# A change to a kernel

A Trainium2 kernel in raw Bass. Each change is traced through the code before it is run; then its result is given, and at the end why.

## The inputs

From the reference program:

~~~python
kernel_name = 'mk_metaformer_d1_conv_nchw128_r2_b13d08'
~~~

The reference program's inputs, by name, type and shape:

~~~text
x: float32 [4, 64, 128, 128]
L0_conv_Wq: float32 [64, 64]
L0_conv_bq: float32 [64]
L0_conv_Wkv: float32 [64, 128]
L0_conv_bkv: float32 [128]
L0_conv_rel_bias: float32 [225, 4]
L0_conv_Wproj: float32 [64, 64]
L0_conv_bproj: float32 [64]
L0_ffn_router_w: float32 [64, 8]
L0_ffn_router_b: float32 [8]
L0_ffn_expert_w: float32 [8, 64, 64]
L0_ffn_expert_b: float32 [8, 64]
~~~

## The kernel

This version passes the check below. Parts that the changes do not touch are left out, as marked.

~~~python
from collections import namedtuple
from contextlib import ExitStack
import numpy as np
import concourse.bass as bass
from concourse import mybir
F32 = mybir.dt.float32
BF16 = mybir.dt.bfloat16
ALU = mybir.AluOpType
ACT = mybir.ActivationFunctionType
AX = mybir.AxisListType
BATCH, C, H, W = 4, 64, 128, 128
P = 128
HEADS, DH = 4, 16
WS = 8
NTOK = WS * WS
STRIPS = C // 4
PAIRS = 8
UNITS = PAIRS // 2
BANK = 512
EXPERTS = 8
MIXES = EXPERTS
ON_POOL = (2, 6)
ON_DVE = tuple(u for u in range(MIXES) if u not in ON_POOL)
TG = 4
ROWS = 8
GROUPS = C // 4
RING = 4
RSTD_CUTS = (0, 21, 42, 64, 85, 107, 128)
RSTD_PARTS = len(RSTD_CUTS) - 1
CHUNK = 32
PARTS = 3
GROWS = 4 * 2 * EXPERTS
STAGES = ("project", "attend", "output", "route", "mix")
LN_C_EPS, LN_T_EPS = 1e-6, 1e-5
Work = namedtuple("Work", "batch take sums up power", defaults=(None, None, None, None, None))
class Sem:
    def __init__(self, sem, per=1, primed=0):
        self.sem, self.per, self.primed = sem, per, primed
    def at(self, n, k=0):
        return n * self.per + (k + self.primed)
def build(nc, x, wqkv, qkvb, kmask, kbias, wproj, wrout, brout, wexp, bexp, relb, ident, sel, rank, bproj, out):
    ctx = ExitStack()
    with ctx:
        def sb(name, shape, dt=F32):
            return ctx.enter_context(nc.sbuf_tensor(name, shape, dt))
        def sem(name, per=1, primed=0):
            s = Sem(ctx.enter_context(nc.semaphore(name)), per, primed)
            primed_sems.extend([s] * primed)
            return s
        primed_sems = []
        w_qkv = sb("w_qkv", [P, 2, 3, C])
        b_qkv = sb("b_qkv", [P, 3])
        q_bias = sb("q_bias", [P, 1])
        k_mask = sb("k_mask", [P, HEADS])
        k_bias = sb("k_bias", [P, HEADS])
        w_proj = sb("w_proj", [P, 2, C])
        b_proj = sb("b_proj", [C + 1, BANK])
        b_proj_part = sb("b_proj_part", [C + 1, BANK], BF16)
# ... lines 59 to 62 left out
        w_exp = sb("w_exp", [P, MIXES // 2, C])
        b_exp = sb("b_exp", [GROWS, P])
        b_exp_part = sb("b_exp_part", [P, PARTS, P], BF16)
        rel = sb("rel", [P, HEADS * NTOK])
        idn = sb("idn", [P, P])
        idn16 = sb("idn16", [P, P], BF16)
        gate_sel = sb("gate_sel", [GROWS, MIXES, P])
# ... lines 70 to 75 left out
        sums = sb("sums", [P, H, GROUPS // 2])
        sums2 = sb("sums2", [P, H, GROUPS // 2])
        st = sb("st", [P, 5, H])
        rstd = sb("rstd", [P, 2, H])
        m_rstd = sb("m_rstd", [P, 2, H])
        xn = sb("xn", [P, 4, H])
        q_bd = sb("q_bd", [P, 2, PAIRS, 2 * NTOK])
        k_m = sb("k_m", [P, 2, PAIRS, HEADS, NTOK])
        v_t = sb("v_t", [P, UNITS, 2, NTOK])
        v_bd = sb("v_bd", [P, 2, UNITS, 2, HEADS, 2 * DH])
        ones_bd = sb("ones_bd", [P, 2 * DH])
        prob = sb("prob", [P, UNITS, HEADS, 2, NTOK])
        mx = sb("mx", [P, UNITS, 2 * HEADS])
# ... lines 89 to 105 left out
        t_g = sb("t_g", [P, TG, BANK])
        g_copy = sb("g_copy", [P, 2, BANK])
        y_out = sb("y_out", [P, 4, W])
        bank = [ctx.enter_context(nc.psum_tensor(f"bank{i}", [P, BANK], F32)) for i in range(8)]
        B_S = bank[0:2]
        B_T = bank[2]
        B_O = bank[3]
        B_E = bank[4]
        B_P = bank[5]
        B_G = bank[6]
        B_Y = bank[7]
        idn_loaded = ctx.enter_context(nc.semaphore("idn_loaded"))
        loads = ctx.enter_context(nc.semaphore("weights_loaded"))
        x_loaded = [Sem(ctx.enter_context(nc.semaphore(f"x_loaded{r}"))) for r in range(RING)]
        passed = ctx.enter_context(nc.semaphore("passed"))
        stored = ctx.enter_context(nc.semaphore("stored"))
        set_pool = sem("set_pool")
# ... lines 123 to 125 left out
        xt_ready = sem("xt_ready", primed=1)
# ... lines 127 to 132 left out
        mr_ready = sem("mr_ready")
        xn_ready = sem("xn_ready", 2)
        qkv_done = sem("qkv_done", 3, primed=1)
        q_ready = sem("q_ready", 4)
        k_ready = sem("k_ready", HEADS)
        v_ready = sem("v_ready")
        vrow_done = sem("vrow_done")
        vbd_ready = sem("vbd_ready", 2)
        s_done = sem("s_done", UNITS)
        s_biased = sem("s_biased", UNITS)
        mx_ready = sem("mx_ready", UNITS)
        s_shifted = sem("s_shifted", UNITS)
        p_ready = sem("p_ready", UNITS)
        pt_done = sem("pt_done", UNITS)
# ... lines 147 to 177 left out
        recip_rows = nc.dram_tensor("recip_rows", [2 * HEADS, BANK], F32).ap()
# ... lines 179 to 181 left out
        ALL_LOADED = 16 * len(consts)
        block = ctx.enter_context(nc.Block())
        def turned(ap):
            return ap.rearrange("p (a v l) -> p v a l", v=PAIRS, l=4)
# ... lines 186 to 214 left out
        def stages(on):
            return tuple(stage in on for stage in STAGES)
# ... lines 217 to 253 left out
            def slot(j, p, work, on):
                projecting, attending, outputting, routing_on, mixing = stages(on)
                if outputting:
                    cut_sums(j - 1)
                if outputting:
                    spread_reciprocals(j - 1)
                if routing_on:
                    spread_tokens(j - 2, p)
                if work.take:
                    t, r = work.take
                    load(work.batch * GROUPS + t * RING + RING, 2 * r, 2)
                if mixing:
                    store(j - 3)
# ... lines 267 to 272 left out
        def _(pe):
            mm, tr = nc.tensor.matmul, nc.tensor.transpose
            pe.wait_ge(idn_loaded, 16)
            def take(batch, t, r, m, g=None):
                n = 2 * r + m
                dst = B_T if g is not None or m == 0 else B_S[0]
                pe.wait_ge(x_loaded[n].sem, (batch * (GROUPS // RING) + t + 1) * 16)
                if g is None:
                    pe.wait_ge(xt_ready.sem, xt_ready.at(t * RING, max(n - 1, 0)))
                else:
                    pe.wait_ge(pt_ready.sem, pt_ready.at(g, 2 * m + 1))
                for c in range(4):
                    last = tr(dst[:, c * H:(c + 1) * H], x_in[:, n, c, :], idn[:, :])
                last.then_inc(x_turned.sem, 1)
            def project(g, i):
                if i == 1:
# ... lines 289 to 291 left out
                    elif not (isinstance(g, int) and g == 0):
                        pe.wait_ge(sum_copied.sem, sum_copied.at(g - 1))
                elif i == 0:
                    pe.wait_ge(k_ready.sem, k_ready.at(g, HEADS))
                else:
                    pe.wait_ge(q_ready.sem, q_ready.at(g, 4))
                for half in range(2):
                    for ab in range(2):
                        src = xn[:, :, :].rearrange("p c (hh n ab l) -> p (c hh) n ab l", hh=2, n=2, ab=2)[:, :, :, ab, :]
                        last = mm(B_P[C * ab:C * ab + C, 256 * half:256 * half + 256], w_qkv[:, half, i, :], src,
                                  start=True, stop=True, skip_group_check=True)
                last.then_inc(qkv_done.sem, 1)
            def turn_values(g, attending):
                pe.wait_ge(v_ready.sem, v_ready.at(g, 1))
                if attending:
                    pe.wait_ge(pt_ready.sem, pt_ready.at(g - 1, 4))
                for i in range(UNITS):
                    last = tr(B_T[:, i * P:(i + 1) * P], v_t[:, i, :, :].rearrange("p n t -> p (n t)"), idn[:, :])
                last.then_inc(vrow_done.sem, 1)
            def scores(g, p, i):
                if i == 0:
                    pe.wait_ge(q_ready.sem, q_ready.at(g, 4))
                    pe.wait_ge(k_ready.sem, k_ready.at(g, HEADS))
                if i >= 2:
                    pe.wait_ge(s_biased.sem, s_biased.at(g, i - 1))
                elif not (isinstance(g, int) and g == 0):
                    pe.wait_ge(s_biased.sem, s_biased.at(g - 1, i + 3))
                for n in range(2):
                    w = UNITS * n + i
                    last = mm(B_S[i % 2][:, n * 256:(n + 1) * 256], q_bd[:, p, w, :], k_m[:, p, w, :, :].rearrange("p h k -> p (h k)"),
                              start=True, stop=True, skip_group_check=True)
                last.then_inc(s_done.sem, 1)
            def turn_probs(g, i, work):
                pe.wait_ge(p_ready.sem, p_ready.at(g, i + 1))
                if i == 0:
                    pe.wait_ge(vbd_ready.sem, vbd_ready.at(g, 2))
                elif i in (1, 3) and work.take:
                    t, r = work.take
                    pe.wait_ge(xt_ready.sem, xt_ready.at(work.batch * GROUPS + t * RING, 2 * r + i // 2 + 1))
                else:
                    pe.wait_ge(pt_ready.sem, pt_ready.at(g, i))
                for h in range(HEADS):
                    last = tr(B_T[:, h * P:(h + 1) * P], prob[:, i, h].rearrange("p n k -> p (n k)"), idn[:, :])
                last.then_inc(pt_done.sem, 1)
# ... lines 336 to 406 left out
            def experts(g, pair):
# ... lines 408 to 413 left out
                for a in range(2):
                    mm(B_Y[C * a:C * a + C, :], w_exp[:, pair, :], t_g[:, (2 * pair + a) % TG, :], start=False,
                       stop=(pair == MIXES // 2 - 1), skip_group_check=True).then_inc(y_done.sem, 1)
            def slot(j, p, work, on):
                projecting, attending, outputting, routing_on, mixing = stages(on)
                if isinstance(j, int) and j == 0:
                    pe.wait_ge(set_dve.sem, SET_DVE)
                if attending:
                    scores(j, p, 2)
                if outputting:
                    values(j - 1, 1 - p)
                    prob_sums(j - 1)
# ... lines 426 to 435 left out
                    turn_tokens(j - 2)
                if work.take:
                    take(work.batch, *work.take, 0, j)
                if attending:
                    scores(j, p, 3)
                    turn_probs(j, 1, work)
                if mixing:
                    gates(j - 3, 1)
                if routing_on:
                    logits(j - 2)
                if mixing:
                    gates(j - 3, 2)
                if projecting:
                    project(j + 1, 0)
# ... lines 450 to 473 left out
                    experts(j - 3, 2)
                if projecting:
                    turn_values(j + 1, attending)
                    scores(j + 1, 1 - p, 1)
                if mixing:
                    experts(j - 3, 3)
            def weights(batch):
                pe.wait_ge(loads, ALL_LOADED)
                pe.wait_ge(set_pool.sem, SET_POOL)
            def first_take(batch, t, r):
                for m in range(2):
                    take(batch, t, r, m)
            pipeline(pe, slot, first_take, weights, lambda batch: None)
        @block.scalar
        def _(act):
            A = nc.scalar.activation
            def take(batch, t, r, m, src):
                n = batch * GROUPS + t * RING
                plane = (n % (2 * GROUPS)) * 4
                dst = xt[:, bass.ds(plane + (2 * r + m) * 4, 4), :]
                act.wait_ge(x_turned.sem, x_turned.at(n, 2 * r + m + 1))
                act.sem_inc(passed, 1)
                A(dst, src[:, :].rearrange("p (c h) -> p c h", c=4), ACT.Copy).then_inc(xt_ready.sem, 1)
            def square_planes(batch, t, r, m):
                n = batch * GROUPS + t * RING
                plane = (n % (2 * GROUPS)) * 4
                act.wait_ge(xt_ready.sem, xt_ready.at(n, 2 * r + m + 1))
                act.wait_ge(part_sums.sem, part_sums.at(n + 2 * r))
                act.sem_inc(passed, 1)
                A(x_sq[:, m], xt[:, bass.ds(plane + (2 * r + m) * 4, 4), :], ACT.Square).then_inc(sq_ready.sem, 1)
            def first_take(batch, t, r):
                for m in range(2):
                    take(batch, t, r, m, (B_T, B_S[0])[m])
                for m in range(2):
                    square_planes(batch, t, r, m)
            def first_root(batch):
                act.wait_ge(loads, ALL_LOADED)
                A(q_bias[:, :], b_qkv[:, 0:1], ACT.Copy, scale=float(DH) ** -0.5).then_inc(set_act.sem, 1)
                act.wait_ge(set_act.sem, 1)
                act.wait_ge(set_pool.sem, SET_POOL)
                act.wait_ge(stat.sem, stat.at(batch, 6))
                A(rstd[:, 1, :], st[:, 4, :], ACT.Sqrt).then_inc(root_ready.sem, 1)
            def copy_q(g, p):
                act.wait_ge(qkv_done.sem, qkv_done.at(g, 2))
                for ab in range(2):
                    rows = slice(C * ab, C * ab + C)
                    for half in range(2):
                        A(q_bd[rows, p, :, ab * NTOK:(ab + 1) * NTOK].rearrange("p v (r l a) -> p v r l a", a=2, l=4)[
                            :, :, :, :, half],
                          turned(B_P[rows, 256 * half:256 * half + 256]), ACT.Identity, bias=q_bias[rows, :],
                          scale=float(DH) ** -0.5).then_inc(q_ready.sem, 1)
            def copy_k(g, p, heads):
                act.wait_ge(qkv_done.sem, qkv_done.at(g, 1))
                for h in heads:
                    A(k_m[:, p, :, h, :].rearrange("p v (a l) -> p v a l", l=4), turned(B_P[:, :]), ACT.Identity,
                      bias=k_bias[:, h:h + 1], scale=k_mask[:, h:h + 1]).then_inc(k_ready.sem, 1)
            def copy_v(g):
                act.wait_ge(qkv_done.sem, qkv_done.at(g, 3))
                A(v_t[:, :, :, :].rearrange("p i n (a l) -> p n i a l", l=4),
                  B_P[:, :].rearrange("p (a n i l) -> p n i a l", n=2, i=UNITS, l=4), ACT.Identity,
                  bias=b_qkv[:, 2:3]).then_inc(v_ready.sem, 1)
            def spread_values(g, p):
                act.wait_ge(vrow_done.sem, vrow_done.at(g, 1))
                for n in range(2):
                    rows, cols = slice(C * n, C * n + C), slice(DH * n, DH * n + DH)
                    A(v_bd[rows, p].rearrange("p i b h c -> p (i b h) c")[:, :, cols],
                      B_T[rows, :].rearrange("p (s c) -> p s c", c=DH), ACT.Copy).then_inc(vbd_ready.sem, 1)
            def exps(g, i):
                act.wait_ge(s_shifted.sem, s_shifted.at(g, i + 1))
                A(prob[:, i], prob[:, i], ACT.Exp).then_inc(p_ready.sem, 1)
            def copy_probs(g, i):
                act.wait_ge(pt_done.sem, pt_done.at(g, i + 1))
                A(prob_t[:, i].rearrange("p h q -> p (h q)"), B_T[:, :], ACT.Copy).then_inc(pt_ready.sem, 1)
            def copy_sums(g):
                act.wait_ge(sum_done.sem, sum_done.at(g, 1))
                A(sum_b[:, :], B_P[:, :], ACT.Copy).then_inc(sum_copied.sem, 1)
# ... lines 550 to 552 left out
            def copy_tokens(g):
                act.wait_ge(tt_done.sem, tt_done.at(g, 1))
                act.wait_ge(t_spread.sem, t_spread.at(g))
                A(t_rout[:, :], B_E[:, :], ACT.Copy).then_inc(tt_ready.sem, 1)
            def gate_exp(g):
                act.wait_ge(route.sem, route.at(g, ROUTE_GAP))
                A(rs[:, 3, :], rs[:, 2, :], ACT.Exp).then_inc(e_ready.sem, 1)
                act.wait_ge(e_ready.sem, e_ready.at(g, 1))
                A(rs[:, 4, :], rs[:, 3, :], ACT.Copy, bias=1.0).then_inc(e_ready.sem, 1)
            def copy_turned_gates(g):
                act.wait_ge(gt_done.sem, gt_done.at(g, 1))
                A(g_t[0:GROWS, :], B_G[:, :].bitcast(BF16)[0:GROWS, 0:BANK], ACT.Copy).then_inc(gt_ready.sem, 1)
            def copy_gates(g, u):
                act.wait_ge(gate_done.sem, gate_done.at(g, u + 1))
                A(g_copy[:, ON_POOL.index(u) % 2, :], B_G[:, :], ACT.Copy).then_inc(g_copied.sem, 1)
            def copy_result(g):
                act.wait_ge(y_done.sem, y_done.at(g, MIXES))
                act.wait_ge(stored, g * 32 + 1)
                A(y_out[:, :, :].rearrange("p k w -> p (k w)"), B_Y[:, :], ACT.Copy).then_inc(y_ready.sem, 1)
            def slot(j, p, work, on):
                projecting, attending, outputting, routing_on, mixing = stages(on)
                if attending:
                    exps(j, 0)
                if routing_on:
                    square(j - 2)
                if outputting:
                    copy_sums(j - 1)
                if attending:
                    copy_probs(j, 0)
                if mixing:
                    copy_turned_gates(j - 3)
                if attending:
                    exps(j, 1)
                if projecting:
                    copy_k(j + 1, 1 - p, (0, 1))
                if routing_on:
                    copy_tokens(j - 2)
                if work.take:
                    take(work.batch, *work.take, 0, B_T)
                if projecting:
                    copy_k(j + 1, 1 - p, (2, 3))
                if attending:
                    copy_probs(j, 1)
                    exps(j, 2)
                if mixing:
                    copy_gates(j - 3, 2)
                if projecting:
                    copy_q(j + 1, 1 - p)
                if attending:
                    exps(j, 3)
                    copy_probs(j, 2)
                if work.take:
                    square_planes(work.batch, *work.take, 0)
                if routing_on:
                    gate_exp(j - 2)
                if work.take:
                    take(work.batch, *work.take, 1, B_T)
                if projecting:
                    copy_v(j + 1)
                if mixing:
                    copy_gates(j - 3, 6)
                if attending:
                    copy_probs(j, 3)
                if work.take:
                    square_planes(work.batch, *work.take, 1)
                if projecting:
                    spread_values(j + 1, 1 - p)
                if mixing:
                    copy_result(j - 3)
            pipeline(act, slot, first_take, first_root, lambda batch: None)
        @block.vector
        def _(dve):
            V = nc.vector
# ... lines 626 to 688 left out
            def first_deviations():
# ... lines 690 to 694 left out
                dve.wait_ge(newton.sem, 2)
                V.tensor_tensor(half, half, r_std, ALU.mult).then_inc(newton.sem, 1)
                dve.wait_ge(newton.sem, 3)
                V.tensor_scalar(half, half, -0.5, 1.5, ALU.mult, ALU.add).then_inc(newton.sem, 1)
                dve.wait_ge(newton.sem, 4)
                V.tensor_tensor(r_std, r_std, half, ALU.mult).then_inc(rstd_ready.sem, RSTD_PARTS)
            def first_statistics(batch):
                statistics(batch)
                first_deviations()
                prepare_weights()
            def bias_and_max(g, i):
                dve.wait_ge(s_done.sem, s_done.at(g, i + 1))
                V.tensor_tensor(
                    prob[:, i].rearrange("p h n k -> p n h k"),
                    B_S[i % 2][:, :].rearrange("p (n h k) -> p n h k", n=2, h=HEADS),
                    rel[:, :].rearrange("p (h k) -> p h k", h=HEADS).unsqueeze(1).broadcast_to([P, 2, HEADS, NTOK]),
                    ALU.add).then_inc(s_biased.sem, 1)
                dve.wait_ge(s_biased.sem, s_biased.at(g, i + 1))
                V.tensor_reduce(mx[:, i, :], prob[:, i].rearrange("p h n k -> p (h n) k"), AX.X,
                                ALU.max).then_inc(mx_ready.sem, 1)
            def reciprocals(g):
                dve.wait_ge(sum_cut.sem, sum_cut.at(g, 16))
# ... lines 717 to 744 left out
            def routing(g, first_step, last_step):
                logits, lg, lead, hot, rest, gates = (
                    B_E[:, n * ROUTE_AT:(n + 1) * ROUTE_AT].rearrange("p (r e) -> p r e", e=EXPERTS) for n in range(6))
                by_pair = [t.rearrange("p (k a) e -> p k (a e)", a=2) for t in (gates, hot)]
                first = first_hot[:, :, :]
                top, gap, e, share, rank = (rs[:, n, :] for n in (0, 2, 3, 4, 5))
                for step in range(first_step, last_step + 1):
                    if step == 0:
                        dve.wait_ge(logits_done.sem, logits_done.at(g, 1))
                        V.tensor_tensor(lg, logits, b_rout[:, :, :], ALU.add).then_inc(route.sem, 1)
                        continue
                    dve.wait_ge(route.sem, route.at(g, step))
                    if step == 1:
                        V.tensor_reduce(top, lg, AX.X, ALU.max).then_inc(route.sem, 1)
                    elif step == 2:
                        V.tensor_tensor(lead, lg, over_experts(top), ALU.subtract).then_inc(route.sem, 1)
                    elif step == 3:
                        V.scalar_tensor_tensor(out=hot, in0=lead, scalar=0.0, in1=e_rank[:, :, :], op0=ALU.is_equal,
                                               op1=ALU.mult).then_inc(route.sem, 1)
                    elif step == 4:
                        V.tensor_reduce(rank, hot, AX.X, ALU.max).then_inc(route.sem, 1)
                    elif step == 5:
                        V.tensor_tensor(first, hot, over_experts(rank), ALU.is_equal).then_inc(route.sem, 1)
                    elif step == 6:
                        V.scalar_tensor_tensor(out=rest, in0=first, scalar=-3.0e38, in1=lead, op0=ALU.mult,
                                               op1=ALU.add).then_inc(route.sem, 1)
                    elif step == 7:
                        V.tensor_reduce(gap, rest, AX.X, ALU.max).then_inc(route.sem, 1)
                    elif step == 8:
                        V.tensor_tensor(lead, rest, over_experts(gap), ALU.subtract).then_inc(route.sem, 1)
                    elif step == 9:
                        V.scalar_tensor_tensor(out=hot, in0=lead, scalar=0.0, in1=e_rank[:, :, :], op0=ALU.is_equal,
                                               op1=ALU.mult).then_inc(route.sem, 1)
                    elif step == 10:
                        V.tensor_reduce(rank, hot, AX.X, ALU.max).then_inc(route.sem, 1)
                    elif step == 11:
                        V.tensor_tensor(lead, hot, over_experts(rank), ALU.is_equal).then_inc(route.sem, 1)
                    elif step == 12:
                        dve.wait_ge(e_ready.sem, e_ready.at(g, 1))
                        V.tensor_tensor(rest, lead, over_experts(e), ALU.mult).then_inc(route.sem, 1)
                    elif step == 13:
                        dve.wait_ge(e_ready.sem, e_ready.at(g, 2))
                        V.reciprocal(share, share).then_inc(route.sem, 1)
                    elif step == 14:
                        V.tensor_tensor(hot, rest, first, ALU.add).then_inc(route.sem, 1)
                    elif step == 15:
                        V.tensor_tensor(gates, hot, over_experts(share), ALU.mult).then_inc(route.sem, 1)
                    elif step == 16:
                        V.tensor_copy(g3[:, :, 0, :], by_pair[0]).then_inc(route.sem, 1)
                    elif step == 17:
                        V.tensor_tensor(by_pair[1], by_pair[0], g3[:, :, 0, :], ALU.subtract).then_inc(route.sem, 1)
                    elif step == 18:
                        V.tensor_copy(g3[:, :, 1, :], by_pair[1]).then_inc(route.sem, 1)
                    elif step == 19:
                        V.tensor_tensor(g3[:, :, 2, :], by_pair[1], g3[:, :, 1, :], ALU.subtract).then_inc(route.sem, 1)
            def gate(g, p, u):
                dve.wait_ge(gate_done.sem, gate_done.at(g, u + 1))
                if u == 0:
                    dve.wait_ge(t_spread.sem, t_spread.at(g, 64))
                dve.wait_ge(y_done.sem, y_done.at(g, max(u - TG + 1, 0)))
                V.tensor_tensor(t_g[:, u % TG, :], t_t[:, p, u % 2, :], B_G[:, :], ALU.mult).then_inc(tg_dve.sem, 1)
            def slot(j, p, work, on):
                projecting, attending, outputting, routing_on, mixing = stages(on)
                if attending:
                    bias_and_max(j, 1)
                if routing_on:
                    token_variance(j - 2)
                if attending:
                    bias_and_max(j, 2)
                if work.sums:
                    sum_planes(work.batch, *work.sums)
                if mixing:
                    gate(j - 3, 1 - p, 0)
                if outputting:
                    reciprocals(j - 1)
                if work.sums:
                    sum_squares(work.batch, *work.sums)
                if mixing:
                    gate(j - 3, 1 - p, 1)
                if attending:
                    bias_and_max(j, 3)
                if routing_on:
                    routing(j - 2, 0, 4)
                if mixing:
                    gate(j - 3, 1 - p, 3)
                if routing_on:
                    routing(j - 2, 5, 8)
                if mixing:
                    gate(j - 3, 1 - p, 4)
                if outputting:
                    normalise(j - 1)
                if mixing:
                    gate(j - 3, 1 - p, 5)
                if projecting:
                    bias_and_max(j + 1, 0)
                if routing_on:
                    routing(j - 2, 9, 13)
                if work.up:
                    statistics(work.batch)
                if outputting:
                    add_input(j - 1, 1 - p)
                if mixing:
                    gate(j - 3, 1 - p, 7)
                if outputting:
                    token_mean(j - 1, 1 - p)
                if routing_on:
                    routing(j - 2, 14, 19)
            pipeline(dve, slot, first_sums, first_statistics, lambda batch: None)
        @block.gpsimd
        def _(pool):
            G = nc.gpsimd
            G.memset(mhalf[:, :], -0.5).then_inc(set_pool.sem, 1)
            pool.wait_ge(set_pool.sem, 1)
            for p in range(2):
                G.memset(q_bd[:, p], 0.0).then_inc(set_pool.sem, 1)
                pool.wait_ge(set_pool.sem, 2 + p)
            pool.wait_ge(set_pool.sem, SET_POOL)
            def scaled_means(batch):
                par = batch % 2
                pool.wait_ge(rstd_ready.sem, rstd_ready.at(batch, RSTD_PARTS))
                G.tensor_tensor(m_rstd[:, bass.ds(par, 1), :].rearrange("p o h -> p (o h)"), st[:, 2, :],
                                rstd[:, bass.ds(par, 1), :].rearrange("p o h -> p (o h)"),
                                ALU.mult).then_inc(mr_ready.sem, 1)
                pool.wait_ge(mr_ready.sem, mr_ready.at(batch, 1))
                pool.sem_inc(passed, 1)
            def inverse_deviation(batch, part):
# ... lines 871 to 875 left out
            def normalise_input(g):
                par = (g % (2 * STRIPS)) // STRIPS
                pool.wait_ge(qkv_done.sem, qkv_done.at(g))
                pool.sem_inc(passed, 1)
                G.tensor_tensor(xn[:, :, :], xt[:, bass.ds((g % (2 * STRIPS)) * 4, 4), :],
                                rstd[:, bass.ds(par, 1), :].broadcast_to([P, 4, H]), ALU.mult).then_inc(xn_ready.sem, 1)
                pool.wait_ge(xn_ready.sem, xn_ready.at(g, 1))
                G.tensor_tensor(xn[:, :, :], xn[:, :, :], m_rstd[:, bass.ds(par, 1), :].broadcast_to([P, 4, H]),
                                ALU.subtract).then_inc(xn_ready.sem, 1)
            def shift(g, i):
                pool.wait_ge(mx_ready.sem, mx_ready.at(g, i + 1))
                sc = prob[:, i].rearrange("p h n k -> p (h n) k")
                G.tensor_tensor(sc, sc, mx[:, i, :].unsqueeze(2).broadcast_to([P, 2 * HEADS, NTOK]),
                                ALU.subtract).then_inc(s_shifted.sem, 1)
            def over_c(v):
                return v.unsqueeze(2).broadcast_to([P, ROWS, C])
            def centre_tokens(g, p):
                pool.wait_ge(lsum.sem, lsum.at(g, 2))
                G.tensor_tensor(xc[:, :, :], x2[:, p], over_c(ln[:, 1, :]), ALU.subtract).then_inc(xc_ready.sem, 1)
            def scale_tokens(g):
                pool.wait_ge(lvar.sem, lvar.at(g, 2))
                G.tensor_tensor(ln[:, 3, :], ln[:, 2, :], mhalf[:, 0:ROWS], ALU.pow).then_inc(lrstd.sem, 1)
                pool.wait_ge(lrstd.sem, lrstd.at(g, 1))
                G.tensor_tensor(t_n[:, :, :], xc[:, :, :], over_c(ln[:, 3, :]), ALU.mult).then_inc(t_ready.sem, 1)
            def gate(g, p, u):
                n = ON_POOL.index(u)
                pool.wait_ge(g_copied.sem, g_copied.at(g, n + 1))
                if n == 0:
                    pool.wait_ge(t_spread.sem, t_spread.at(g, 64))
                pool.wait_ge(y_done.sem, y_done.at(g, max(u - TG + 1, 0)))
                G.tensor_tensor(t_g[:, u % TG, :], t_t[:, p, u % 2, :], g_copy[:, n % 2, :],
                                ALU.mult).then_inc(tg_pool.sem, 1)
            def slot(j, p, work, on):
                projecting, attending, outputting, routing_on, mixing = stages(on)
                if attending:
                    shift(j, 1)
                if routing_on:
                    scale_tokens(j - 2)
                if attending:
                    shift(j, 2)
                if work.power is not None:
                    inverse_deviation(work.batch, work.power)
                if attending:
                    shift(j, 3)
                if mixing:
                    gate(j - 3, 1 - p, 2)
                if work.power is not None:
                    inverse_deviation(work.batch, work.power + 1)
                if work.power == RSTD_PARTS - 2:
                    scaled_means(work.batch)
                if projecting and not (isinstance(j, int) and j == LAST - 1):
                    normalise_input(j + 2)
                if mixing:
                    gate(j - 3, 1 - p, 6)
                if projecting:
                    shift(j + 1, 0)
                if outputting:
                    centre_tokens(j - 1, 1 - p)
            def first_means(batch):
                scaled_means(batch)
                normalise_input(0)
            pipeline(pool, slot, lambda batch, t, r: None, lambda batch: None, first_means)
SET_DVE = 15 + 2 + 3 * PARTS - 1
PART_ROWS = (0, 32, 64)
SET_POOL = 3
LAST = BATCH * STRIPS - 1
ROUTE_GAP = 8
ROUTE_AT = 64
LN_AT = 448
def rel_index():
    m = np.arange(NTOK)
    r, c = m // 4 % 8, 2 * (m % 4) + m // 32
    return (m[:, None] // WS - r[None, :] + WS - 1) * (2 * WS - 1) + m[:, None] % WS - c[None, :] + WS - 1
_SHAPE = (BATCH, C, H, W)
def kernel(x, L0_conv_Wq, L0_conv_bq, L0_conv_Wkv, L0_conv_bkv, L0_conv_rel_bias, L0_conv_Wproj, L0_conv_bproj,
# ... lines 951 to 967 left out
        bexp[:PARTS, g, :, g, :] = a["eb"]
        for e in range(EXPERTS):
            sel[:PARTS, g, e, e // 2 * 2 + g, e % 2, :] = 1.0
    kmask = np.zeros((2, HEADS, DH, HEADS), f)
    kbias = np.zeros((2, HEADS, DH, HEADS), f)
    for h in range(HEADS):
        kmask[:, h, :, h] = 1.0
        kbias[:, h, :, h] = a["bkv"][:C].reshape(HEADS, DH)[h]
    wproj = np.zeros((HEADS, 2, DH, 2, C), f)
    for n in range(2):
        wproj[:, n, :, n, :] = a["wp"].reshape(HEADS, DH, C)
    relb = a["rel"][rel_index()].transpose(0, 2, 1).reshape(NTOK, HEADS * NTOK)
    arrays = {
        "x": a["x"],
        "wqkv": np.stack([np.concatenate([wqkv, zero]), np.concatenate([zero, wqkv])], 1),
        "qkvb": np.concatenate([qkvb, qkvb]),
        "kmask": kmask.reshape(P, HEADS),
        "kbias": kbias.reshape(P, HEADS),
        "wproj": wproj.reshape(P, 2, C),
        "wrout": np.concatenate([np.concatenate([a["rw"], no_router], 1), np.concatenate([no_router, a["rw"]], 1)]),
        "brout": np.broadcast_to(a["rb"], (P, ROWS, EXPERTS)),
# ... lines 989 to 998 left out
    args = [nc.dram_tensor(f"in_{k}", v.shape, F32, kind="ExternalInput").ap() for k, v in arrays.items()]
    out = nc.dram_tensor("out_y", _SHAPE, F32, kind="ExternalOutput").ap()
# ... lines 1001 to 1004 left out
~~~

## The check

Each version is built for the chip and then run in the instruction-level simulator with its race detector on. The run must end, and the outputs must be finite and agree with the reference within bounds. A version can fail by a data race, a semaphore race, a deadlock, NaN or inf, wrong values, a read of memory that it has not written, or a refusal by the build. The simulator fills memory that was never written with NaN and refuses most reads of bytes that still belong to an earlier tile. The race detector takes semaphore waits and drains, with what follows from them, as order. Queue order serves between TensorE's matmuls and transposes, except in the row-tile case below; on another engine it does not order a compute instruction's write after an earlier compute instruction's read, whatever the distance. It also counts as data races, when nothing orders them, two engines on one PSUM bank and 32-partition quadrant, reads included; two matmuls from different row tiles of one tiling mode into one bank and quadrant; and two Pool instructions in which different Q7 cores both read or both write the same 16 partitions, the cores being counted from each operand's start partition. A wait on an engine's compute instruction covers its earlier compute instructions. Most reads of SBUF or PSUM bytes last written under another tensor's name are refused, padding included.

## Change 1, to the kernel above

~~~diff
--- before.py
+++ after.py
@@ -51,8 +51,8 @@
         w_qkv = sb("w_qkv", [P, 2, 3, C])
         b_qkv = sb("b_qkv", [P, 3])
         q_bias = sb("q_bias", [P, 1])
-        k_mask = sb("k_mask", [P, HEADS])
-        k_bias = sb("k_bias", [P, HEADS])
+        k_mask = sb("k_mask", [P, 2])
+        k_bias = sb("k_bias", [P, 2])
         w_proj = sb("w_proj", [P, 2, C])
         b_proj = sb("b_proj", [C + 1, BANK])
         b_proj_part = sb("b_proj_part", [C + 1, BANK], BF16)
@@ -63,7 +63,7 @@
         w_exp = sb("w_exp", [P, MIXES // 2, C])
         b_exp = sb("b_exp", [GROWS, P])
         b_exp_part = sb("b_exp_part", [P, PARTS, P], BF16)
-        rel = sb("rel", [P, HEADS * NTOK])
+        rel = sb("rel", [P, HEADS * 2 * NTOK])
         idn = sb("idn", [P, P])
         idn16 = sb("idn16", [P, P], BF16)
         gate_sel = sb("gate_sel", [GROWS, MIXES, P])
@@ -79,8 +79,8 @@
         rstd = sb("rstd", [P, 2, H])
         m_rstd = sb("m_rstd", [P, 2, H])
         xn = sb("xn", [P, 4, H])
-        q_bd = sb("q_bd", [P, 2, PAIRS, 2 * NTOK])
-        k_m = sb("k_m", [P, 2, PAIRS, HEADS, NTOK])
+        q_t = sb("q_t", [P, 2, PAIRS, NTOK])
+        k_m = sb("k_m", [P, 2, PAIRS, 2, NTOK])
         v_t = sb("v_t", [P, UNITS, 2, NTOK])
         v_bd = sb("v_bd", [P, 2, UNITS, 2, HEADS, 2 * DH])
         ones_bd = sb("ones_bd", [P, 2 * DH])
@@ -106,14 +106,9 @@
         t_g = sb("t_g", [P, TG, BANK])
         g_copy = sb("g_copy", [P, 2, BANK])
         y_out = sb("y_out", [P, 4, W])
-        bank = [ctx.enter_context(nc.psum_tensor(f"bank{i}", [P, BANK], F32)) for i in range(8)]
-        B_S = bank[0:2]
-        B_T = bank[2]
-        B_O = bank[3]
-        B_E = bank[4]
-        B_P = bank[5]
-        B_G = bank[6]
-        B_Y = bank[7]
+        B_S = ctx.enter_context(nc.psum_tensor("bank_s", [P, 2, 2, 2, 2, NTOK], F32))
+        B_T, B_O, B_E, B_P, B_G, B_Y = (
+            ctx.enter_context(nc.psum_tensor(f"bank_{n}", [P, BANK], F32)) for n in "toepgy")
         idn_loaded = ctx.enter_context(nc.semaphore("idn_loaded"))
         loads = ctx.enter_context(nc.semaphore("weights_loaded"))
         x_loaded = [Sem(ctx.enter_context(nc.semaphore(f"x_loaded{r}"))) for r in range(RING)]
@@ -133,14 +128,14 @@
         mr_ready = sem("mr_ready")
         xn_ready = sem("xn_ready", 2)
         qkv_done = sem("qkv_done", 3, primed=1)
-        q_ready = sem("q_ready", 4)
-        k_ready = sem("k_ready", HEADS)
+        q_ready = sem("q_ready", 2)
+        k_ready = sem("k_ready", 2)
         v_ready = sem("v_ready")
         vrow_done = sem("vrow_done")
         vbd_ready = sem("vbd_ready", 2)
-        s_done = sem("s_done", UNITS)
-        s_biased = sem("s_biased", UNITS)
-        mx_ready = sem("mx_ready", UNITS)
+        s_done = sem("s_done", 2)
+        s_biased = sem("s_biased", 2)
+        mx_ready = sem("mx_ready", 2)
         s_shifted = sem("s_shifted", UNITS)
         p_ready = sem("p_ready", UNITS)
         pt_done = sem("pt_done", UNITS)
@@ -275,7 +270,7 @@
             pe.wait_ge(idn_loaded, 16)
             def take(batch, t, r, m, g=None):
                 n = 2 * r + m
-                dst = B_T if g is not None or m == 0 else B_S[0]
+                dst = B_T if g is not None or m == 0 else B_S[:, 0].rearrange("p u e n k -> p (u e n k)")
                 pe.wait_ge(x_loaded[n].sem, (batch * (GROUPS // RING) + t + 1) * 16)
                 if g is None:
                     pe.wait_ge(xt_ready.sem, xt_ready.at(t * RING, max(n - 1, 0)))
@@ -292,9 +287,9 @@
                     elif not (isinstance(g, int) and g == 0):
                         pe.wait_ge(sum_copied.sem, sum_copied.at(g - 1))
                 elif i == 0:
-                    pe.wait_ge(k_ready.sem, k_ready.at(g, HEADS))
+                    pe.wait_ge(k_ready.sem, k_ready.at(g, 2))
                 else:
-                    pe.wait_ge(q_ready.sem, q_ready.at(g, 4))
+                    pe.wait_ge(q_ready.sem, q_ready.at(g, 2))
                 for half in range(2):
                     for ab in range(2):
                         src = xn[:, :, :].rearrange("p c (hh n ab l) -> p (c hh) n ab l", hh=2, n=2, ab=2)[:, :, :, ab, :]
@@ -308,18 +303,20 @@
                 for i in range(UNITS):
                     last = tr(B_T[:, i * P:(i + 1) * P], v_t[:, i, :, :].rearrange("p n t -> p (n t)"), idn[:, :])
                 last.then_inc(vrow_done.sem, 1)
-            def scores(g, p, i):
-                if i == 0:
-                    pe.wait_ge(q_ready.sem, q_ready.at(g, 4))
-                    pe.wait_ge(k_ready.sem, k_ready.at(g, HEADS))
-                if i >= 2:
-                    pe.wait_ge(s_biased.sem, s_biased.at(g, i - 1))
-                elif not (isinstance(g, int) and g == 0):
-                    pe.wait_ge(s_biased.sem, s_biased.at(g - 1, i + 3))
-                for n in range(2):
-                    w = UNITS * n + i
-                    last = mm(B_S[i % 2][:, n * 256:(n + 1) * 256], q_bd[:, p, w, :], k_m[:, p, w, :, :].rearrange("p h k -> p (h k)"),
-                              start=True, stop=True, skip_group_check=True)
+            def scores(g, p, pair):
+                if pair == 0:
+                    pe.wait_ge(q_ready.sem, q_ready.at(g, 2))
+                    pe.wait_ge(k_ready.sem, k_ready.at(g, 2))
+                if not (isinstance(g, int) and g == 0 and pair == 0):
+                    pe.wait_ge(s_biased.sem, s_biased.at(g, pair))
+                for i in range(2):
+                    for n in range(2):
+                        for b in range(2):
+                            for hp in range(2):
+                                rows = slice(C * b + 2 * DH * hp, C * b + 2 * DH * hp + 2 * DH)
+                                w = UNITS * n + 2 * pair + i
+                                last = mm(B_S[C * b:C * b + C, hp, i, :, n, :], q_t[rows, p, w, :], k_m[rows, p, w, :, :],
+                                          start=True, stop=True, skip_group_check=True)
                 last.then_inc(s_done.sem, 1)
             def turn_probs(g, i, work):
                 pe.wait_ge(p_ready.sem, p_ready.at(g, i + 1))
@@ -419,7 +416,7 @@
                 if isinstance(j, int) and j == 0:
                     pe.wait_ge(set_dve.sem, SET_DVE)
                 if attending:
-                    scores(j, p, 2)
+                    scores(j, p, 1)
                 if outputting:
                     values(j - 1, 1 - p)
                     prob_sums(j - 1)
@@ -436,13 +433,14 @@
                     turn_tokens(j - 2)
                 if work.take:
                     take(work.batch, *work.take, 0, j)
-                if attending:
-                    scores(j, p, 3)
+                if attending and not work.take:
                     turn_probs(j, 1, work)
                 if mixing:
                     gates(j - 3, 1)
                 if routing_on:
                     logits(j - 2)
+                if attending and work.take:
+                    turn_probs(j, 1, work)
                 if mixing:
                     gates(j - 3, 2)
                 if projecting:
@@ -474,7 +472,6 @@
                     experts(j - 3, 2)
                 if projecting:
                     turn_values(j + 1, attending)
-                    scores(j + 1, 1 - p, 1)
                 if mixing:
                     experts(j - 3, 3)
             def weights(batch):
@@ -493,7 +490,7 @@
                 dst = xt[:, bass.ds(plane + (2 * r + m) * 4, 4), :]
                 act.wait_ge(x_turned.sem, x_turned.at(n, 2 * r + m + 1))
                 act.sem_inc(passed, 1)
-                A(dst, src[:, :].rearrange("p (c h) -> p c h", c=4), ACT.Copy).then_inc(xt_ready.sem, 1)
+                A(dst, src.rearrange("p (c h) -> p c h", c=4), ACT.Copy).then_inc(xt_ready.sem, 1)
             def square_planes(batch, t, r, m):
                 n = batch * GROUPS + t * RING
                 plane = (n % (2 * GROUPS)) * 4
@@ -503,7 +500,7 @@
                 A(x_sq[:, m], xt[:, bass.ds(plane + (2 * r + m) * 4, 4), :], ACT.Square).then_inc(sq_ready.sem, 1)
             def first_take(batch, t, r):
                 for m in range(2):
-                    take(batch, t, r, m, (B_T, B_S[0])[m])
+                    take(batch, t, r, m, (B_T[:, :], B_S[:, 0].rearrange("p u e n k -> p (u e n k)"))[m])
                 for m in range(2):
                     square_planes(batch, t, r, m)
             def first_root(batch):
@@ -515,18 +512,14 @@
                 A(rstd[:, 1, :], st[:, 4, :], ACT.Sqrt).then_inc(root_ready.sem, 1)
             def copy_q(g, p):
                 act.wait_ge(qkv_done.sem, qkv_done.at(g, 2))
-                for ab in range(2):
-                    rows = slice(C * ab, C * ab + C)
-                    for half in range(2):
-                        A(q_bd[rows, p, :, ab * NTOK:(ab + 1) * NTOK].rearrange("p v (r l a) -> p v r l a", a=2, l=4)[
-                            :, :, :, :, half],
-                          turned(B_P[rows, 256 * half:256 * half + 256]), ACT.Identity, bias=q_bias[rows, :],
-                          scale=float(DH) ** -0.5).then_inc(q_ready.sem, 1)
-            def copy_k(g, p, heads):
+                for half in range(2):
+                    A(q_t[:, p].rearrange("p v (r l a) -> p v r l a", a=2, l=4)[:, :, :, :, half],
+                      turned(B_P[:, 256 * half:256 * half + 256]), ACT.Identity, bias=q_bias[:, :],
+                      scale=float(DH) ** -0.5).then_inc(q_ready.sem, 1)
+            def copy_k(g, p, e):
                 act.wait_ge(qkv_done.sem, qkv_done.at(g, 1))
-                for h in heads:
-                    A(k_m[:, p, :, h, :].rearrange("p v (a l) -> p v a l", l=4), turned(B_P[:, :]), ACT.Identity,
-                      bias=k_bias[:, h:h + 1], scale=k_mask[:, h:h + 1]).then_inc(k_ready.sem, 1)
+                A(k_m[:, p, :, e, :].rearrange("p v (a l) -> p v a l", l=4), turned(B_P[:, :]), ACT.Identity,
+                  bias=k_bias[:, e:e + 1], scale=k_mask[:, e:e + 1]).then_inc(k_ready.sem, 1)
             def copy_v(g):
                 act.wait_ge(qkv_done.sem, qkv_done.at(g, 3))
                 A(v_t[:, :, :, :].rearrange("p i n (a l) -> p n i a l", l=4),
@@ -571,42 +564,40 @@
                 A(y_out[:, :, :].rearrange("p k w -> p (k w)"), B_Y[:, :], ACT.Copy).then_inc(y_ready.sem, 1)
             def slot(j, p, work, on):
                 projecting, attending, outputting, routing_on, mixing = stages(on)
-                if attending:
-                    exps(j, 0)
                 if routing_on:
                     square(j - 2)
+                if attending:
+                    exps(j, 1)
                 if outputting:
                     copy_sums(j - 1)
                 if attending:
                     copy_probs(j, 0)
                 if mixing:
                     copy_turned_gates(j - 3)
-                if attending:
-                    exps(j, 1)
-                if projecting:
-                    copy_k(j + 1, 1 - p, (0, 1))
+                if projecting:
+                    copy_k(j + 1, 1 - p, 0)
+                    copy_k(j + 1, 1 - p, 1)
                 if routing_on:
                     copy_tokens(j - 2)
                 if work.take:
-                    take(work.batch, *work.take, 0, B_T)
-                if projecting:
-                    copy_k(j + 1, 1 - p, (2, 3))
+                    take(work.batch, *work.take, 0, B_T[:, :])
                 if attending:
                     copy_probs(j, 1)
                     exps(j, 2)
                 if mixing:
                     copy_gates(j - 3, 2)
+                if attending:
+                    exps(j, 3)
                 if projecting:
                     copy_q(j + 1, 1 - p)
                 if attending:
-                    exps(j, 3)
                     copy_probs(j, 2)
                 if work.take:
                     square_planes(work.batch, *work.take, 0)
                 if routing_on:
                     gate_exp(j - 2)
                 if work.take:
-                    take(work.batch, *work.take, 1, B_T)
+                    take(work.batch, *work.take, 1, B_T[:, :])
                 if projecting:
                     copy_v(j + 1)
                 if mixing:
@@ -616,6 +607,7 @@
                 if work.take:
                     square_planes(work.batch, *work.take, 1)
                 if projecting:
+                    exps(j + 1, 0)
                     spread_values(j + 1, 1 - p)
                 if mixing:
                     copy_result(j - 3)
@@ -702,15 +694,16 @@
                 statistics(batch)
                 first_deviations()
                 prepare_weights()
-            def bias_and_max(g, i):
-                dve.wait_ge(s_done.sem, s_done.at(g, i + 1))
-                V.tensor_tensor(
-                    prob[:, i].rearrange("p h n k -> p n h k"),
-                    B_S[i % 2][:, :].rearrange("p (n h k) -> p n h k", n=2, h=HEADS),
-                    rel[:, :].rearrange("p (h k) -> p h k", h=HEADS).unsqueeze(1).broadcast_to([P, 2, HEADS, NTOK]),
-                    ALU.add).then_inc(s_biased.sem, 1)
-                dve.wait_ge(s_biased.sem, s_biased.at(g, i + 1))
-                V.tensor_reduce(mx[:, i, :], prob[:, i].rearrange("p h n k -> p (h n) k"), AX.X,
+            def bias(g, pair):
+                dve.wait_ge(s_done.sem, s_done.at(g, pair + 1))
+                V.tensor_tensor(prob[:, 2 * pair:2 * pair + 2].rearrange("p i (g e) n k -> p g i (e n k)", e=2),
+                                B_S[:, :, :].rearrange("p g i e n k -> p g i (e n k)"),
+                                rel[:, :].rearrange("p (g s) -> p g s", g=2).unsqueeze(2).broadcast_to(
+                                    [P, 2, 2, HEADS * NTOK]), ALU.add).then_inc(s_biased.sem, 1)
+            def maxima(g, pair):
+                dve.wait_ge(s_biased.sem, s_biased.at(g, pair + 1))
+                V.tensor_reduce(mx[:, 2 * pair:2 * pair + 2, :].rearrange("p i s -> p (i s)"),
+                                prob[:, 2 * pair:2 * pair + 2].rearrange("p i h n k -> p (i h n) k"), AX.X,
                                 ALU.max).then_inc(mx_ready.sem, 1)
             def reciprocals(g):
                 dve.wait_ge(sum_cut.sem, sum_cut.at(g, 16))
@@ -806,11 +799,11 @@
             def slot(j, p, work, on):
                 projecting, attending, outputting, routing_on, mixing = stages(on)
                 if attending:
-                    bias_and_max(j, 1)
+                    bias(j, 1)
                 if routing_on:
                     token_variance(j - 2)
                 if attending:
-                    bias_and_max(j, 2)
+                    maxima(j, 1)
                 if work.sums:
                     sum_planes(work.batch, *work.sums)
                 if mixing:
@@ -821,31 +814,27 @@
                     sum_squares(work.batch, *work.sums)
                 if mixing:
                     gate(j - 3, 1 - p, 1)
-                if attending:
-                    bias_and_max(j, 3)
-                if routing_on:
-                    routing(j - 2, 0, 4)
+                if routing_on:
+                    routing(j - 2, 0, 8)
                 if mixing:
                     gate(j - 3, 1 - p, 3)
-                if routing_on:
-                    routing(j - 2, 5, 8)
-                if mixing:
                     gate(j - 3, 1 - p, 4)
+                if projecting:
+                    bias(j + 1, 0)
+                if mixing:
+                    gate(j - 3, 1 - p, 5)
                 if outputting:
                     normalise(j - 1)
-                if mixing:
-                    gate(j - 3, 1 - p, 5)
-                if projecting:
-                    bias_and_max(j + 1, 0)
+                if projecting:
+                    maxima(j + 1, 0)
                 if routing_on:
                     routing(j - 2, 9, 13)
+                if mixing:
+                    gate(j - 3, 1 - p, 7)
                 if work.up:
                     statistics(work.batch)
                 if outputting:
                     add_input(j - 1, 1 - p)
-                if mixing:
-                    gate(j - 3, 1 - p, 7)
-                if outputting:
                     token_mean(j - 1, 1 - p)
                 if routing_on:
                     routing(j - 2, 14, 19)
@@ -855,10 +844,6 @@
             G = nc.gpsimd
             G.memset(mhalf[:, :], -0.5).then_inc(set_pool.sem, 1)
             pool.wait_ge(set_pool.sem, 1)
-            for p in range(2):
-                G.memset(q_bd[:, p], 0.0).then_inc(set_pool.sem, 1)
-                pool.wait_ge(set_pool.sem, 2 + p)
-            pool.wait_ge(set_pool.sem, SET_POOL)
             def scaled_means(batch):
                 par = batch % 2
                 pool.wait_ge(rstd_ready.sem, rstd_ready.at(batch, RSTD_PARTS))
@@ -883,7 +868,7 @@
                 G.tensor_tensor(xn[:, :, :], xn[:, :, :], m_rstd[:, bass.ds(par, 1), :].broadcast_to([P, 4, H]),
                                 ALU.subtract).then_inc(xn_ready.sem, 1)
             def shift(g, i):
-                pool.wait_ge(mx_ready.sem, mx_ready.at(g, i + 1))
+                pool.wait_ge(mx_ready.sem, mx_ready.at(g, i // 2 + 1))
                 sc = prob[:, i].rearrange("p h n k -> p (h n) k")
                 G.tensor_tensor(sc, sc, mx[:, i, :].unsqueeze(2).broadcast_to([P, 2 * HEADS, NTOK]),
                                 ALU.subtract).then_inc(s_shifted.sem, 1)
@@ -907,16 +892,13 @@
                                 ALU.mult).then_inc(tg_pool.sem, 1)
             def slot(j, p, work, on):
                 projecting, attending, outputting, routing_on, mixing = stages(on)
-                if attending:
-                    shift(j, 1)
                 if routing_on:
                     scale_tokens(j - 2)
                 if attending:
                     shift(j, 2)
+                    shift(j, 3)
                 if work.power is not None:
                     inverse_deviation(work.batch, work.power)
-                if attending:
-                    shift(j, 3)
                 if mixing:
                     gate(j - 3, 1 - p, 2)
                 if work.power is not None:
@@ -929,6 +911,7 @@
                     gate(j - 3, 1 - p, 6)
                 if projecting:
                     shift(j + 1, 0)
+                    shift(j + 1, 1)
                 if outputting:
                     centre_tokens(j - 1, 1 - p)
             def first_means(batch):
@@ -937,7 +920,7 @@
             pipeline(pool, slot, lambda batch, t, r: None, lambda batch: None, first_means)
 SET_DVE = 15 + 2 + 3 * PARTS - 1
 PART_ROWS = (0, 32, 64)
-SET_POOL = 3
+SET_POOL = 1
 LAST = BATCH * STRIPS - 1
 ROUTE_GAP = 8
 ROUTE_AT = 64
@@ -968,21 +951,21 @@
         bexp[:PARTS, g, :, g, :] = a["eb"]
         for e in range(EXPERTS):
             sel[:PARTS, g, e, e // 2 * 2 + g, e % 2, :] = 1.0
-    kmask = np.zeros((2, HEADS, DH, HEADS), f)
-    kbias = np.zeros((2, HEADS, DH, HEADS), f)
+    kmask = np.zeros((2, HEADS, DH, 2), f)
+    kbias = np.zeros((2, HEADS, DH, 2), f)
     for h in range(HEADS):
-        kmask[:, h, :, h] = 1.0
-        kbias[:, h, :, h] = a["bkv"][:C].reshape(HEADS, DH)[h]
+        kmask[:, h, :, h % 2] = 1.0
+        kbias[:, h, :, h % 2] = a["bkv"][:C].reshape(HEADS, DH)[h]
     wproj = np.zeros((HEADS, 2, DH, 2, C), f)
     for n in range(2):
         wproj[:, n, :, n, :] = a["wp"].reshape(HEADS, DH, C)
-    relb = a["rel"][rel_index()].transpose(0, 2, 1).reshape(NTOK, HEADS * NTOK)
+    relb = np.repeat(a["rel"][rel_index()].transpose(0, 2, 1)[:, :, None], 2, 2).reshape(NTOK, HEADS * 2 * NTOK)
     arrays = {
         "x": a["x"],
         "wqkv": np.stack([np.concatenate([wqkv, zero]), np.concatenate([zero, wqkv])], 1),
         "qkvb": np.concatenate([qkvb, qkvb]),
-        "kmask": kmask.reshape(P, HEADS),
-        "kbias": kbias.reshape(P, HEADS),
+        "kmask": kmask.reshape(P, 2),
+        "kbias": kbias.reshape(P, 2),
         "wproj": wproj.reshape(P, 2, C),
         "wrout": np.concatenate([np.concatenate([a["rw"], no_router], 1), np.concatenate([no_router, a["rw"]], 1)]),
         "brout": np.broadcast_to(a["rb"], (P, ROWS, EXPERTS)),
~~~

### Trace

1. The diff, hunk by hunk.
- `k_mask`, `k_bias` become [P,2]; `rel` becomes [P,512]; `q_bd` becomes `q_t` [P,2,8,64]; `k_m` becomes [P,2,8,2,64].
- `B_S` becomes one PSUM tensor [P,2,2,2,2,64]; six single banks follow.
- `q_ready`, `k_ready`, `s_done`, `s_biased`, `mx_ready` get per=2.
- PE `take` views `B_S[:,0]`; `project` waits follow the new counts.
- `scores` works per pair: 16 matmuls on 32-row slices.
- PE slot: `scores(j,p,1)` first, two calls removed, `turn_probs(j,1)` moves later when `work.take`.
- ACT: `copy_q` two ops, `copy_k` one per `e`, `exps` reordered, `exps(j+1,0)` added at the end.
- DVE: `bias_and_max` splits into `bias` and `maxima`; slot reordered.
- Pool: `q_bd` memsets removed, `shift` waits `i//2+1`, `SET_POOL=1`.
- Host: masks by `h%2`, `relb` repeated over n.

2. Space. `B_S` holds 1024 fp32 = 4 KiB = two banks; with six more, 8 banks. `hp` is the outermost free dim with 512 elements, so `hp` picks the bank. SBUF shrinks: `q` 8 to 4 KiB, `k_m` 16 to 8 KiB, `rel` +1 KiB.

3. Values of `scores`. Rows start at `64b+32hp` = 0, 32, 64, 96. Partitions are (b, head, dh), so a slice holds heads 2hp and 2hp+1. `k_mask[:, e]` keeps head 2hp+e, so column block e contracts that head only. The output `B_S[64b:64b+64, hp, i, :, n, :]` is 64 queries × (e,k). `bias` maps `prob` head (g e) to `B_S` g=hp with (e n k), and `rel` is (h n k) = (g)(e n k). The layouts agree. `q_t` needs no zero fill, since `copy_q` writes both `half` values on all partitions; `SET_POOL=1` matches the one remaining memset.

4. Do two row tiles hit one bank and quadrant? Row tiles map as: rows 0 to bank 0, partitions 0-63; rows 32 to bank 1, 0-63; rows 64 to bank 0, 64-127; rows 96 to bank 1, 64-127. Each bank × quadrant has exactly one row tile. The Trainium skill, PSUM — Partial Sum Buffer, states that `first_mm` clears bits, not data. Every matmul has `start=True` on its own columns, so earlier results stay. The Trainium skill, TensorE: Matmul & The Clock Gate, lists 0/32/64/96 as tile positions and says matmuls complete in program order, so `last.then_inc(s_done)` covers all 16.

5. Reuse of `B_S`. `scores(g,0)` waits `s_biased >= 2g`, which is `bias(g-1,1)`; `scores(g,1)` waits `2g+1`, which is `bias(g,0)`. For g=0, pair 1 waits 1; for g=63, it waits 127. `bias` waits `s_done >= 2g+pair+1`. The call `scores(j+1,1-p,0)` is not printed (PE slot lines 426-435 and 450-473 are left out). Both printed directions on the two banks are closed by these waits.

6. Counts. `copy_q` and `copy_k` each give 2 increments per group, matching `at(g,2)`. `shift(g,0)`, `shift(g,1)` wait `2g+1`; `shift(g,2)`, `shift(g,3)` wait `2g+2`. `s_shifted` and `p_ready` still rise in order 0..3: `exps(0,0)` runs in the slot that projects group 0, then 1, 2, 3.

7. Is the `bias(j,1)` write of `prob[:,2:4]` ordered after PE's `turn_probs(j-1,2)` and `(j-1,3)` reads? It waits on `scores(j,1)`, the first PE work of slot j, queued behind all of slot j-1. Covered by TensorE order.

8. Is the `bias(j+1,0)` write of `prob[:,0:2]` ordered after `turn_probs(j,0)` and `(j,1)`? It waits on `scores(j+1,0)`, which waits `q_ready.at(j+1,2)`. `copy_q(j+1)` waits on `project(j+1,0)`, printed after both positions of `turn_probs(j,1)`. Earlier ACT and Pool accesses to those units chain in through `p_ready`.

9. Overwrite of `q_t`/`k_m` parity `1-p`. Last read by `scores(j-1,1)` in slot j-1. `copy_k(j+1)` waits `qkv_done.at(j+1,1)`; with primed=1 that is 3(j+1)+2... `at` gives `3(j+1)+1+1`.

10. Correction to step 9: with one primed increment, value `3g+k+1` means k projections of group g are done, so `at(j+1,1)` is the first projection of j+1, issued in slot j. It lies behind `scores(j-1,1)` on PE, which closes the reuse.

11. Overwrite of `mx`. `maxima(j,1)` overwrites what `shift(j-1,2)`, `shift(j-1,3)` read. Chain: `s_biased` ← `s_done(j,1)` ← PE passed `turn_probs(j-1,3)` ← `p_ready` ← `exps` ← `s_shifted`. For `maxima(j+1,0)` the chain runs through `turn_probs(j,1)` to `shift(j,1)`, by step 8.

12. `B_T`. `take(...,0,j)` waits `pt_ready.at(j,1)`. `turn_probs(j,1)` with a take waits `xt_ready`, and ACT's `take` precedes `copy_probs(j,1)`; the later position keeps those waits. `turn_probs(j+1,0)` waits `vbd_ready`; `spread_values(j+1)` now sits behind `exps(j+1,0)`, which touches only `prob`.

13. Does `exps(j+1,0)` in slot j close a cycle? It needs Pool `shift(j+1,0)` ← DVE `maxima(j+1,0)` ← `bias(j+1,0)` ← `scores(j+1,0)`. Ahead on DVE: `gate(j-3,4)`, `gate(j-3,5)` wait `y_done` 1 and 2, that is `experts(j-3,0)`; `normalise(j-1)` is left out. Ahead on Pool: `gate(j-3,6)` waits on `copy_gates(j-3,6)`, earlier in ACT's slot, and `y_done` 3. Behind it on ACT are `spread_values` and `copy_result`, needed by the next slot. `experts(j-3,3)` needs DVE `gate(7)`, behind `routing(9,13)`, whose `e_ready` comes from `gate_exp`, earlier on ACT than `exps(j+1,0)`.

14. Does `bias(j+1,0)` moved ahead of `gate(j-3,5)` block PE? A cycle needs `scores(j+1,0)` queued behind PE work that waits on `gate(5)` or `normalise(j-1)`. Printed: `experts(j-3,2)`, consumer of gates 4 and 5, ends the left-out stretch. The order within lines 450-473 is not printed. The printed lines show no cycle.

15. `routing(j-2,0,8)` now precedes `gate(3)`. Step 0 needs `logits(j-2)`, printed before `gates(j-3,2)`. `logits` precedes `turn_probs(j,1)` under a take and needs `copy_tokens`, which ACT issues before its `take`. ACT's `exps(j,1)` needs `shift(j,1)` from slot j-1, and `exps(j,2)`, `exps(j,3)` need `maxima(j,1)`, early in DVE's slot. No wait points backwards.

16. DVE neighbours. `add_input` then `token_mean` are now adjacent; their waits are left out. `maxima` waits on `s_biased` for its own `bias`. `gate(3)` and `gate(4)` write `t_g` slots 3 and 0, each behind its `gate_done` wait.

17. Weighing. No printed line shows a fault. The riskiest new access is the 32-row matmul group into `B_S`, closed by `B_S[C*b:C*b+C, hp, ...]` giving each row tile its own bank and quadrants. Next is the early `bias(j+1,0)`, whose PE partner is unprinted, then the strided output and row-96 operand at build. The forecast is a pass.

Verdict before the run: it passes the check (chance of passing: 66 in 100).

### Result

The version passed the check. It also gave the right result on a Trainium2 chip.

## Why change 1 passed

A near version failed with a data race:

~~~text
PsumBankConflict: PSUM bank conflict (core 0): PE WRITE(bank_s) and the earlier PE WRITE(bank_s) both use PSUM bank 1, partitions 0-31, and nothing orders them: the earlier instruction is PE instruction #74 and engine PE is only synchronized with PE instructions through #72. PSUM collision: two Tensor Engine matmuls from different row tiles (stationary operands at SBUF partitions 32 and 0, tiling mode 32x64) write the same PSUM bank quadrant (partitions 0-63 and 0-63) without ordering. The PE array runs different row tiles of one tiling mode concurrently; on trn2 this is NRT error 1004 (PSUM_COLLISION) at 4 or more fp32 columns per matmul and silently wrong sums at 1-2 columns.
[cut]
~~~

From that version to this one (the hunks that bear on the fault; 19 others are left out):

~~~diff
--- before.py
+++ after.py
@@ -107,5 +107,5 @@
         g_copy = sb("g_copy", [P, 2, BANK])
         y_out = sb("y_out", [P, 4, W])
-        B_S = ctx.enter_context(nc.psum_tensor("bank_s", [P, 2, 2, HEADS * NTOK], F32))
+        B_S = ctx.enter_context(nc.psum_tensor("bank_s", [P, 2, 2, 2, 2, NTOK], F32))
         B_T, B_O, B_E, B_P, B_G, B_Y = (
             ctx.enter_context(nc.psum_tensor(f"bank_{n}", [P, BANK], F32)) for n in "toepgy")
@@ -304,21 +304,18 @@
                     last = tr(B_T[:, i * P:(i + 1) * P], v_t[:, i, :, :].rearrange("p n t -> p (n t)"), idn[:, :])
                 last.then_inc(vrow_done.sem, 1)
-            def scores(g, p, i):
-                if i == 0:
+            def scores(g, p, pair):
+                if pair == 0:
                     pe.wait_ge(q_ready.sem, q_ready.at(g, 2))
                     pe.wait_ge(k_ready.sem, k_ready.at(g, 2))
-                if i >= 2:
-                    pe.wait_ge(s_biased.sem, s_biased.at(g, i - 1))
-                elif not (isinstance(g, int) and g == 0):
-                    pe.wait_ge(s_biased.sem, s_biased.at(g - 1, i + 3))
-                for step in range(2):
-                    for b in range(2):
-                        for hp in range(2):
-                            n = hp ^ step
-                            rows = slice(C * b + 2 * DH * hp, C * b + 2 * DH * hp + 2 * DH)
-                            at = 2 * NTOK * hp
-                            last = mm(B_S[C * b:C * b + C, n, i % 2, at:at + 2 * NTOK], q_t[rows, p, UNITS * n + i, :],
-                                      k_m[rows, p, UNITS * n + i].rearrange("p e k -> p (e k)"), start=True, stop=True,
-                                      skip_group_check=True)
+                if not (isinstance(g, int) and g == 0 and pair == 0):
+                    pe.wait_ge(s_biased.sem, s_biased.at(g, pair))
+                for i in range(2):
+                    for n in range(2):
+                        for b in range(2):
+                            for hp in range(2):
+                                rows = slice(C * b + 2 * DH * hp, C * b + 2 * DH * hp + 2 * DH)
+                                w = UNITS * n + 2 * pair + i
+                                last = mm(B_S[C * b:C * b + C, hp, i, :, n, :], q_t[rows, p, w, :], k_m[rows, p, w, :, :],
+                                          start=True, stop=True, skip_group_check=True)
                 last.then_inc(s_done.sem, 1)
             def turn_probs(g, i, work):
~~~

The weakest place is `scores`, which now issues 16 matmuls from four 32-row tiles (rows 0, 32, 64, 96) with no wait between them. The deciding rule is in the message and in the Trainium skill, PSUM — Partial Sum Buffer: matmuls from different row tiles of one tiling mode must not write one bank and quadrant unordered, and queue order does not serve there.

The line that keeps it right is the output `B_S[C * b:C * b + C, hp, i, :, n, :]`. In `[P, 2, 2, 2, 2, NTOK]`, one step of `hp` is 2·2·2·64 = 512 fp32, one bank. `b` picks partitions 0-63 or 64-127. The same `b` and `hp` fix `rows`, so among these matmuls each bank and quadrant belongs to one row tile.

The near version chose the bank by `n = hp ^ step`. At `step` 0, `b` = 0, `hp` = 1 wrote bank 1, partitions 0-63, from rows 32. At `step` 1, `b` = 0, `hp` = 0 wrote the same bank and partitions from rows 0, three matmuls later. This matches the message: bank 1, operands at partitions 32 and 0, with #74 likely the call's second matmul. The columns were disjoint (`at` = 128 and 0), which does not avoid the collision.

The trace in hindsight. Step 4 decided it: it mapped rows 0, 32, 64 and 96 each to their own bank and partition half.



Several steps rested on left-out lines. Steps 5 and 14 needed the place of `scores(j+1,1-p,0)`. Step 6 assumed how `pipeline` runs the first slot. Steps 7, 8, 10 and 11 assumed the places of unprinted `turn_probs` and `project` calls. Step 15 guessed that `logits` "needs `copy_tokens`". Steps 13 and 16 left the waits of `normalise` and `token_mean` open.

The run settles these: it ended with no cycle and no race. The build accepted the strided PSUM output and the operand at row 96, and the chip run gave right values with them.

To carry over. When a change splits a matmul into 32-row tiles, list for every matmul of one tiling mode its operand start row, output bank and output quadrants, and check that no bank and quadrant receives two different start rows with nothing ordering them. Disjoint columns within the bank do not remove the conflict.
